# A change to a kernel

A Trainium2 kernel in raw Bass. Each change is traced through the code before it is run; then its result is given, and at the end why.

## The inputs

The reference program's inputs, by name, type and shape:

~~~text
x: float32 [4, 256, 256]
ctx_2048: float32 [4, 256, 256]
L0_ffn_router_weight: float32 [16, 256]
L0_ffn_router_bias: float32 [16]
L0_ffn_gate_up_proj: float32 [16, 256, 512]
L0_ffn_gate_up_proj_bias: float32 [16, 512]
L0_ffn_down_proj: float32 [16, 256, 256]
L0_ffn_down_proj_bias: float32 [16, 256]
~~~

## The kernel

This version passes the check below. Parts that the changes do not touch are left out, as marked.

~~~python
import math
from contextlib import ExitStack
import concourse.bass as bass
from concourse import mybir
# ... lines 5 to 10 stand in the diff
ACT = mybir.ActivationFunctionType
AX = mybir.AxisListType
P = 128
# ... lines 14 to 17 left out
TOP_K = 4
WARM_UP = 36
def xattn_moe(nc, x, ctx_in, w_router, b_router, w_gu, b_gu, w_dn, b_dn, score_dram, out):
    B, S, D = x.shape
    E = w_router.shape[0]
    H = 16
    HD = D // H
    PAIRS = H // 2
    T = B * S
    NT = T // P
    TB = S // P
    KD = D // P
    F = w_dn.shape[1]
    FD = F // P
    SC = 1.0 / HD ** 0.5
    ST = 64
    UNITS = 6
    W = KD * 2 * F + FD * D
    NB = T * TOP_K // P + E - 1
    NB_PAD = NB + NB % 2
    XG = 6
    ST_RING, P_RING = 4, 12
# ... lines 40 to 42 left out
    with ExitStack() as es:
        def sb(name, shape, dt=F32):
            return es.enter_context(nc.sbuf_tensor(name, shape, dt))
        def sem(name):
            return es.enter_context(nc.semaphore(name))
        ps = es.enter_context(nc.psum_tensor("ps", [P, 8, 512], F32))
        SCORE, WORK, PVB = (0, 1, 2, 3), (4, 5, 6), 7
# ... lines 50 to 52 left out
        iota_c = sb("iota_c", [P, P])
        tok_id = sb("tok_id", [P, NT])
        pad_id = sb("pad_id", [P, 1])
        row_i = sb("row_i", [P, 1], I32)
# ... lines 57 to 67 stand in the diff
        stacks = w_all[:, 10:16, :].rearrange("p e n -> p (e n)")
        half_st = 2 * TB * H * ST
        q_stack = stacks[:, 0:half_st].rearrange("p (a t h c) -> p a t h c", a=2, t=TB, h=H).bitcast(F32R)
        k_stack = stacks[:, half_st:2 * half_st].rearrange("p (a t h c) -> p a t h c", a=2, t=TB, h=H).bitcast(F32R)
        raw_b = w_all[:, 5, 0:2 * F + D]
# ... lines 73 to 75 left out
        y_ext = sb("y_ext", [P, NT, D + E])
# ... lines 77 to 83 left out
        q_t = sb("q_t", [P, 2, PAIRS, S], F32R)
        k_t = sb("k_t", [P, 2, PAIRS, S], F32R)
        v_aug = sb("v_aug", [P, 2, TB, H, 32])
        neg_max = sb("neg_max", [P, 2, TB, 2, 2, 4])
        max_t = stacks[0:PAIRS, 2 * half_st:E * W - 10 * W].rearrange("p (a h s) -> p a h s", a=2, h=2).bitcast(F32R)
# ... lines 89 to 96 stand in the diff
        bias_w = sb("bias_w", [P, 2 * F + D], BF16)
        bias_1 = sb("bias_1", [P, 2 * F + D], BF16)
        logits = sb("logits", [P, NT, E])
# ... lines 100 to 112 stand in the diff
        low_i = sb("low_i", [P, NT * TOP_K], I32)
# ... lines 114 to 121 stand in the diff
        slots_t = sb("slots_t", [P, P], F32R)
        pad_f = sb("pad_f", [P, NB_PAD])
# ... lines 124 to 137 left out
        x_in = [sem(f"x_in{b}") for b in range(B)]
        ctx_dma = [sem(f"ctx_in{b}") for b in range(B)]
        small_in = sem("small_in")
        bias_in = sem("bias_in")
# ... lines 142 to 147 stand in the diff
        dve_step = sem("dve_step")
        var_ready = sem("var_ready")
# ... lines 150 to 157 left out
        work_full = sem("work_full")
        work_act = sem("work_act")
        work_dve = sem("work_dve")
        max_rows = [[sem(f"max_rows{p}{h}") for h in range(2)] for p in range(2)]
        st_full = sem("st_full")
        exp_done = sem("exp_done")
        sel_done = sem("sel_done")
        pv_done = sem("pv_done")
# ... lines 166 to 168 left out
        raw_b_zero = sem("raw_b_zero")
        ffn_consts = sem("ffn_consts")
        tables_ready = sem("tables_ready")
        bias_ready = sem("bias_ready")
        zero_rows = sem("zero_rows")
# ... lines 174 to 176 left out
        tope_ready = sem("tope_ready")
        mask_ready = sem("mask_ready")
        mask_rep_ready = sem("mask_rep_ready")
        score_ready = sem("score_ready")
        y_out = sem("y_out")
        rank_full = sem("rank_full")
        count_full = sem("count_full")
        vblk_ready = sem("vblk_ready")
        vblk_hot_ready = sem("vblk_hot_ready")
# ... lines 186 to 189 left out
        slots_full = sem("slots_full")
# ... lines 191 to 194 left out
        x_got = [sem(f"x_got{r}") for r in range(XG)]
# ... lines 196 to 214 left out
        def slot(b):
            def of(kind, batch, numbers):
                return [(kind, batch, n) for n in numbers]
            old = b - 1
            if b + 1 < B:
                new = b + 1
                order = [("T", new, (0, 1, 2)), ("V", old, (4,)), ("T", new, (3, 4, 5)), ("V", old, (5,)),
                         ("S", b, (0,)), ("V", old, (6,)), ("T", new, (6,)), ("V", old, (7,)),
                         ("X", new, (0, 1)), ("S", b, (1,)), ("X", new, (2, 3)), ("S", b, (2,)),
                         ("O", old, (0, 1)), ("X", new, (4, 5)), ("T", new, (7,)), ("S", b, (3, 4)),
# ... lines 225 to 242 stand in the diff
        def x_use(n):
            half, n = n // 6, n % 6
# ... lines 245 to 247 left out
            return 1, n % 2, 4 * half + 2 * (n // 2), 2, S
        def st_unit(i):
# ... lines 250 to 256 stand in the diff
        emptied = []
        n_act = n_dve = 0
        for kind, b, n in uses:
# ... lines 260 to 270 left out
        bank_of, before = [], []
        last_use = {}
        free, preamble = WORK + SCORE, None
        for u in steps + late:
            if u[0] == "S" and preamble is None:
                free, preamble = WORK, dict(last_use)
            if u in slot_of:
                bank = min(free, key=lambda k: last_use.get(k, -1))
# ... lines 279 to 281 left out
        def work_bank(use):
            return bank_of[slot_of[use]]
# ... lines 284 to 307 left out
        def pairs_of(part):
            lo, hi = PARTS[part]
            return range(lo * TOP_K, hi * TOP_K)
        block = es.enter_context(nc.Block())
        @block.sync
        def _(sp):
            def load_weights(e, done):
                sp.dma_start(w_all[:, e, 0:KD * 2 * F].rearrange("p (k n) -> p k n", k=KD),
                             w_gu[e].rearrange("(k p) n -> p k n", p=P)).then_inc(done, 16)
                sp.dma_start(w_all[:, e, KD * 2 * F:W].rearrange("p (k n) -> p k n", k=FD),
                             w_dn[e].rearrange("(k p) n -> p k n", p=P)).then_inc(done, 16)
# ... lines 319 to 328 left out
            for b in range(B):
                for half in range(2):
                    sp.wait_ge(*emptied[slot_of[("M", b, half)]])
                    for s in range(2):
                        sp.dma_start(q_t[64 * s + 32:64 * s + 33, b % 2, 4 * half:4 * half + 4, :].bitcast(F32),
                                     max_t[4 * s:4 * s + 4, b % 2, half, :].bitcast(F32)
                                     ).then_inc(max_rows[b % 2][half], 16)
                    if b == 0 and half == 1:
                        sp.wait_ge(raw_b_zero, 1)
# ... lines 338 to 350 stand in the diff
                        sp.dma_start(acc[0][T:T + P, :], zeros[:, 0:D]).then_inc(acc_in, 16)
                        sp.dma_start(acc[1].rearrange("(t p) d -> p t d", p=P),
                                     zeros[:, 0:D].unsqueeze(1).to_broadcast([P, NT + 1, D])).then_inc(acc_in, 16)
# ... lines 354 to 360 stand in the diff
                sp.dma_start(acc[0][b * S:(b + 1) * S, :].rearrange("(t p) d -> p t d", p=P),
                             x_tok[:, TB * b:TB * b + TB, :]).then_inc(acc_in, 16)
            def y_rows(part):
                lo, hi = PARTS[part]
                sp.wait_ge(y_ready, hi)
                sp.wait_ge(score_ready, part + 1)
                sp.dma_start(y_dram[lo * P:hi * P, :].rearrange("(t p) d -> p t d", p=P),
                             y_ext[:, lo:hi, :]).then_inc(y_out, 16)
# ... lines 369 to 380 stand in the diff
                for j in range(4):
                    sp.dma_start(parts[:, s, 2 * j:2 * j + 2, :],
                                 acc[s][2 * j * P:(2 * j + 2) * P, :].rearrange("(t p) d -> p t d", p=P)
                                 ).then_inc(back[j], 16)
            for j in range(4):
                sp.wait_ge(sum_ready, j + 1)
# ... lines 387 to 390 left out
        def _(pool):
            done = [0]
            def step(ins):
                done[0] += 1
                ins.then_inc(pool_step, 1)
            def settle():
                pool.wait_ge(pool_step, done[0])
            step(pool.memset(ident[:, :], 0.0))
            settle()
            pool.affine_select(out=ident[:, :], in_=ident[:, :], compare_op=ALU.not_equal, fill=1.0, base=0,
                               pattern=[[-1, P]], channel_multiplier=1).then_inc(consts, 1)
            step(pool.memset(neg_half[:, :], -0.5))
            def rsqrt(b, which):
                pool.wait_ge(var_ready, B * which + b + 1)
                t = slice(TB * b, TB * b + TB)
                pool.tensor_tensor(rstd[:, which, t], var_eps[:, which, t], neg_half[:, :], ALU.pow
                                   ).then_inc(rstd_ready, 1)
            def stack_pads(par):
# ... lines 409 to 415 stand in the diff
                par = b % 2
                pool.wait_ge(stack_hi, 2 * b + 2)
# ... lines 418 to 423 left out
            def values(b):
# ... lines 425 to 427 left out
                for t in range(TB):
                    pool.tensor_scalar(v_aug[:, b % 2, t, :, 0:HD],
                                       ctx_tok[:, TB * b + t, :].rearrange("p (h d) -> p h d", h=H),
                                       1.0, 1.0, ALU.mult, ALU.mult).then_inc(v_ready, 1)
            def select(u):
                pool.wait_ge(exp_done, u + 1)
                w, n = (S, 2) if u % UNITS < 4 else (P, 4)
                blk = prob[:, u % P_RING, :].rearrange("p (h q) -> p h q", q=w)[:, :, 0:P]
# ... lines 436 to 442 stand in the diff
                          allow_small_or_imprecise_dtypes=True).then_inc(ffn_consts, 1)
# ... lines 444 to 475 stand in the diff
            step(pool.memset(mask_diag[:, :, :], 0.0))
            settle()
            pool.affine_select(out=ident_b[:, :], in_=ident_b[:, :], compare_op=ALU.not_equal, fill=1.0, base=0,
                               pattern=[[-1, P]], channel_multiplier=1).then_inc(consts, 1)
            pool.affine_select(out=mask_diag[:, :, :], in_=mask_diag[:, :, :], compare_op=ALU.is_ge, fill=NEG,
                               base=0, pattern=[[0, 4], [-1, P]], channel_multiplier=1).then_inc(consts, 1)
            for b in range(1, B):
                rsqrt(b, 0)
            pool.memset(v_aug[:, :, :, :, HD:32].rearrange("p a t h c -> p (a t h) c"), 0.0).then_inc(v_pads, 1)
# ... lines 485 to 495 stand in the diff
                    u = 2 * UNITS * b + 2 * n
# ... lines 497 to 501 left out
                        rsqrt(b - 1, 1)
# ... lines 503 to 516 stand in the diff
                                        ).then_inc(x_got[i % XG], 16)
# ... lines 518 to 534 left out
        def _(act):
# ... lines 536 to 549 left out
            def keys_out(b, n):
                t, half, _ = t_use(n)
# ... lines 552 to 558 left out
            def exp_unit(u):
# ... lines 560 to 562 left out
                act.activation(prob[:, u % P_RING, :], ps[:, u % ST_RING, :], ACT.Exp,
                               scale=SC).then_inc(exp_done, 1)
            def output_t(b, s2):
                act.wait_ge(pv_done, 2 * b + s2 + 1)
                if b >= 1:
                    act.wait_ge(work_full, slot_of[("O", b - 1, TB - 1)] + 1)
                act.activation(o_t[:, 2 * s2:2 * s2 + 2, :], ps[:, PVB, :].rearrange("p (g q) -> p g q", g=2),
# ... lines 570 to 589 stand in the diff
                    exp_unit(2 * UNITS * b + 2 * n + 1)
                    if n == 2 and b + 2 < B:
# ... lines 592 to 638 left out
        def _(dve):
            done = [0]
            def step(ins):
                done[0] += 1
                ins.then_inc(dve_step, 1)
            def settle():
                dve.wait_ge(dve_step, done[0])
            def row_stats(i):
                step(dve.bn_stats(stats[:, i, :], x_tok[:, i, :]))
            def variance(b, which):
                settle()
                for i in range(TB * b, TB * b + TB):
                    step(dve.bn_aggr(mv[:, i, :], stats[:, i, :]))
                settle()
                t = slice(TB * b, TB * b + TB)
                dve.tensor_scalar(var_eps[:, which, t], mv[:, t, 1], EPS, None, ALU.add).then_inc(var_ready, 1)
# ... lines 655 to 683 left out
            def attn_out(b):
# ... lines 685 to 692 left out
                settle()
                for t in range(TB):
# ... lines 695 to 700 stand in the diff
                    dve.tensor_tensor(x_tok[:, i, :], x_tok[:, i, :], attn[:, t, :], ALU.add).then_inc(x1_ready, 1)
                dve.wait_ge(x1_ready, TB * (b + 1))
                for t in range(TB):
                    row_stats(TB * b + t)
# ... lines 705 to 713 stand in the diff
                step(dve.tensor_copy(wr_t[:, :, 0:E], wr_ps))
                settle()
# ... lines 716 to 743 stand in the diff
                u = ("L", part, 0)
                if part == 0:
                    dve.wait_ge(small_in, 32)
                dve.wait_ge(work_full, slot_of[u] + 1)
                lg = ps[:, work_bank(u), 0:m * 2 * E].rearrange("p (t c) -> p t c", t=m)
                step(dve.tensor_tensor(logits[:, t, :], lg[:, :, 0:E],
                                       br_sb[:, :].unsqueeze(1).to_broadcast([P, m, E]), ALU.add))
                settle()
                dve.tensor_tensor(logits[:, t, :], lg[:, :, E:2 * E], logits[:, t, :], ALU.add
                                  ).then_inc(work_dve, 1)
# ... lines 754 to 768 stand in the diff
                settle()
                dve.tensor_reduce(mask[:, t, :], onehot[:, tk, :].rearrange("p (t k) e -> p t e k", k=TOP_K),
                                  AX.X, ALU.max).then_inc(mask_ready, 1)
            def router_scores(part):
# ... lines 773 to 806 stand in the diff
                settle()
# ... lines 808 to 819 stand in the diff
                settle()
# ... lines 821 to 848 left out
            for kind, b, n in steps:
                if kind == "T" and t_use(n)[2] == 0:
                    if not by_act(n):
# ... lines 852 to 870 stand in the diff
                    if n == 5 and b >= 1:
                        tokens(b - 1)
# ... lines 873 to 889 stand in the diff
            def gate_out(i):
# ... lines 891 to 919 left out
        def _(pe):
            def claim(use):
                i = slot_of[use]
                if before[i] is not None:
                    pe.wait_ge(*emptied[before[i]])
# ... lines 925 to 931 stand in the diff
                bank = claim(("T", b, n))
# ... lines 933 to 939 left out
            def row_scores(b, n):
# ... lines 941 to 944 left out
                if n % 6 == 0:
# ... lines 946 to 952 stand in the diff
                        pe.matmul(ps[:, banks[s], j * keys:(j + 1) * keys],
                                  q_t[rows, b % 2, p0 + j, t * P:(t + 1) * P],
# ... lines 955 to 960 left out
            def maxima_t(b, half):
                bank = claim(("M", b, half))
# ... lines 963 to 1010 left out
            def output(b, t):
                bank = claim(("O", b, t))
# ... lines 1013 to 1016 left out
            def tokens_t(b):
                bank = claim(("Y", b, 0))
# ... lines 1019 to 1023 left out
                tr.then_inc(work_full, 1)
            def router_logits(part):
                lo, hi = PARTS[part]
                bank = claim(("L", part, 0))
                pe.wait_ge(*emptied[slot_of[("Y", (hi - 1) // TB, 0)]])
                for i in range(lo, hi):
# ... lines 1030 to 1056 stand in the diff
                mm.then_inc(count_full, 1)
            def places():
# ... lines 1059 to 1066 stand in the diff
                if part == len(PARTS) - 1:
                    mm.then_inc(slots_full, 1)
            def block_slots():
                pe.wait_ge(pick_ready, 1)
                pe.wait_ge(tables_ready, 1)
# ... lines 1072 to 1083 left out
            for kind, b, n in steps:
# ... lines 1085 to 1100 left out
                elif kind == "R":
                    ranks(b)
            router_logits(1)
# ... lines 1104 to 1112 stand in the diff
            block_slots()
            def x_turn(i):
                pe.wait_ge(x_got[i % XG], 16 * (i // XG + 1))
# ... lines 1116 to 1119 left out
            def gate_up(i):
                if i == 0:
                    pe.wait_ge(bias_ready, 1)
                    pe.wait_ge(w_early, 6 * 32)
# ... lines 1124 to 1134 stand in the diff
                    mm = pe.matmul(o, x_t[:, i % 3, k, :],
                                   w_all[:, bass.ds(e, 1), k * 2 * F:(k + 1) * 2 * F].rearrange("p a n -> p (a n)"),
                                   start=False, stop=(k == KD - 1))
                mm.then_inc(gu_done, 1)
# ... lines 1139 to 1143 left out
                tr.then_inc(ht_full, 1)
            def down(i):
# ... lines 1146 to 1152 stand in the diff
                    at = KD * 2 * F + f * D
                    mm = pe.matmul(o, hid_t[:, i % 2, f, :],
                                   w_all[:, bass.ds(e, 1), at:at + D].rearrange("p a n -> p (a n)"),
                                   start=False, stop=(f == FD - 1))
                mm.then_inc(dn_done, 1)
# ... lines 1158 to 1171 left out
def kernel(**inputs):
# ... lines 1173 to 1178 left out
    for name in _INS:
        a = _np.ascontiguousarray(inputs[name])
        arrays[f"in_{name}_dram"] = a
        args.append(nc.dram_tensor(f"in_{name}_dram", a.shape, _mybir.dt.from_np(a.dtype), kind="ExternalInput").ap())
# ... lines 1183 to 1188 left out
~~~

## The check

Each version is built for the chip and then run in the instruction-level simulator with its race detector on. The run must end, and the outputs must be finite and agree with the reference within bounds. A version can fail by a data race, a semaphore race, a deadlock, NaN or inf, wrong values, a read of memory that it has not written, or a refusal by the build. The simulator fills memory that was never written with NaN and refuses most reads of bytes that still belong to an earlier tile. The race detector takes semaphore waits and drains, with what follows from them, as order. Queue order serves between TensorE's matmuls and transposes, except in the row-tile case below; on another engine it does not order a compute instruction's write after an earlier compute instruction's read, whatever the distance. It also counts as data races, when nothing orders them, two engines on one PSUM bank and 32-partition quadrant, reads included; two matmuls from different row tiles of one tiling mode into one bank and quadrant; and two Pool instructions in which different Q7 cores both read or both write the same 16 partitions, the cores being counted from each operand's start partition. A wait on an engine's compute instruction covers its earlier compute instructions. Most reads of SBUF or PSUM bytes last written under another tensor's name are refused, padding included.

## Change 1, to the kernel above

~~~diff
--- before.py
+++ after.py
@@ -5,6 +5,7 @@
 F32 = mybir.dt.float32
 F32R = mybir.dt.float32r
 BF16 = mybir.dt.bfloat16
+F16 = mybir.dt.float16
 U32 = mybir.dt.uint32
 I32 = mybir.dt.int32
 ALU = mybir.AluOpType
@@ -57,11 +58,13 @@
         row_e = sb("row_e", [P, 1], I32)
         row_j = sb("row_j", [P, 1], I32)
         row_0 = sb("row_0", [P, 1])
+        row_f = sb("row_f", [P, 1])
         row_thr = sb("row_thr", [P, 1])
         expert_of = sb("expert_of", [P, P], F32R)
         before_b = sb("before_b", [P, P], BF16)
         ones_b = sb("ones_b", [P, P], BF16)
-        sel_e = sb("sel_e", [P, E, P], BF16)
+        sel_e = sb("sel_e", [P, E], BF16)
+        iota_h = sb("iota_h", [P, P], F16)
         zeros = sb("zeros", [P, D + E])
         w_all = sb("w_all", [P, E, W])
         prob = w_all[:, 6:10, :].rearrange("p e (a n) -> p (e a) n", n=512)
@@ -89,8 +92,8 @@
         o_t = sb("o_t", [P, 4, S])
         r_den = sb("r_den", [P, TB, H])
         attn = sb("attn", [P, TB, D])
-        y_hi = sb("y_hi", [P, KD, T], F32R)
-        y_lo = sb("y_lo", [P, KD, T], F32R)
+        y_hi = sb("y_hi", [P, KD, 2, S], F32R)
+        y_lo = sb("y_lo", [P, KD, 2, S], F32R)
         wr_sb = w_all[0:E, 4, 0:D]
         br_sb = sb("br_sb", [P, E])
         wr_t = sb("wr_t", [P, KD, 2 * E], F32R)
@@ -100,13 +103,12 @@
         top8 = sb("top8", [P, NT, 8])
         idx8 = sb("idx8", [P, NT, 8], U32)
         idx_f = sb("idx_f", [P, NT, TOP_K])
-        top_d = sb("top_d", [P, NT, TOP_K])
-        top_e = sb("top_e", [P, NT, TOP_K])
+        logit_d = sb("logit_d", [P, NT, E])
+        logit_e = sb("logit_e", [P, NT, E])
         top_s = sb("top_s", [P, NT])
         top_r = sb("top_r", [P, NT])
-        top_w = sb("top_w", [P, NT, TOP_K])
         onehot = sb("onehot", [P, NT * TOP_K, E])
-        onehot_w = attn.rearrange("p t d -> p (t d)").rearrange("p (j e) -> p j e", e=E)
+        picked = sb("picked", [P, NT * TOP_K, E])
         mask = sb("mask", [P, NT, E], BF16)
         mask_rep = sb("mask_rep", [P, NT, E, 8], BF16)
         rank_i = sb("rank_i", [P, NT * TOP_K], I32)
@@ -114,8 +116,8 @@
         high_i = sb("high_i", [P, NT * TOP_K], I32)
         low_f = sb("low_f", [P, NT * TOP_K])
         vblk_f = sb("vblk_f", [P, NT * TOP_K])
-        low_hot = q_t.rearrange("p a b (c n) -> p (a b c) n", n=P)
-        vblk_hot = k_t.rearrange("p a b (c n) -> p (a b c) n", n=P)
+        low_hot = stacks[:, 4 * W:4 * W + NT * TOP_K * P // 2].bitcast(F16).rearrange("p (j n) -> p j n", n=P)
+        vblk_hot = sb("vblk_hot", [P, NT * TOP_K, P], F16)
         live_b = sb("live_b", [P, 1], BF16)
         live_f = sb("live_f", [P, 1])
         pick = sb("pick", [P, NB_PAD], F32R)
@@ -142,6 +144,7 @@
         w_early = sem("w_early")
         w_mid = sem("w_mid")
         w_late = sem("w_late")
+        w_last = sem("w_last")
         v_pads = sem("v_pads")
         consts = sem("consts")
         pool_step = sem("pool_step")
@@ -225,18 +228,23 @@
                          ("X", new, (6, 7)), ("V", b, (0,)), ("M", new, (0,)), ("X", new, (8, 9)),
                          ("V", b, (1,)), ("X", new, (10, 11)), ("S", b, (5,)), ("V", b, (2, 3)),
                          ("M", new, (1,))]
+                if b == 0:
+                    order.remove(("T", new, (3, 4, 5)))
+                    order[1:1] = [("M", b, (1,)), ("T", new, (3, 4, 5))]
+                if b == 2:
+                    order.append(("Y", 0, (0,)))
             else:
-                order = [("Y", 0, (0,)), ("S", b, (0,)), ("V", old, (4, 5, 6, 7)), ("Y", 1, (0,)),
-                         ("S", b, (1,)), ("O", old, (0, 1)), ("S", b, (2, 3)), ("L", 0, (0,)), ("S", b, (4,)),
-                         ("V", b, (0,)), ("S", b, (5,)), ("V", b, (1, 2, 3, 4)), ("Y", 2, (0,)),
-                         ("V", b, (5, 6, 7)), ("R", 0, (0,)), ("O", b, (0, 1))]
+                order = [("S", b, (0,)), ("V", old, (4, 5, 6, 7)), ("Y", 1, (0,)),
+                         ("S", b, (1,)), ("O", old, (0, 1)), ("L", 0, (0,)), ("S", b, (2, 3, 4)),
+                         ("V", b, (0,)), ("S", b, (5,)), ("V", b, (1, 2, 3)), ("R", 0, (0,)), ("V", b, (4,)),
+                         ("Y", 2, (0,)), ("V", b, (5, 6, 7)), ("O", b, (0, 1))]
             return [u for kind, batch, numbers in order if batch >= 0 for u in of(kind, batch, numbers)]
         first = (("T", (0, 1, 2, 3, 4, 5)), ("X", (0, 1)), ("T", (6,)), ("X", (2, 3)), ("T", (7,)),
-                 ("X", (4, 5, 6, 7, 8, 9, 10, 11)), ("M", (0, 1)))
+                 ("X", (4, 5, 6, 7, 8, 9, 10, 11)), ("M", (0,)))
         steps = [(kind, 0, n) for kind, numbers in first for n in numbers]
         for b in range(B):
             steps += [u for u in slot(b) if u not in steps]
-        late = [("L", 1, 0), ("Y", B - 1, 0), ("L", 2, 0)]
+        late = [("L", 1, 0), ("Y", B - 1, 0), ("R", 1, 0), ("L", 2, 0), ("R", 2, 0)]
         PARTS = [(0, NT // 2), (NT // 2, NT - TB), (NT - TB, NT)]
         def t_use(n):
             return (n // 2) % 2, n // 4, n % 2
@@ -250,7 +258,7 @@
             if i < 4:
                 return i % 2, 2 * (i // 2), 2, 0, 0
             return i % 2, 0, 4, 1, P
-        uses = [u for u in steps + late if u[0] in "TXMOYL"]
+        uses = [u for u in steps + late if u[0] in "TXMOYLR"]
         slot_of = {u: i for i, u in enumerate(uses)}
         def by_act(n):
             return t_use(n)[2] == 1 or n == 0
@@ -338,13 +346,14 @@
                         for j in range(3):
                             sp.dma_start(raw_b[32 * j:32 * j + E, 0:2 * F], b_gu[:, :]).then_inc(bias_in, 16)
                             sp.dma_start(raw_b[32 * j:32 * j + E, 2 * F:2 * F + D], b_dn[:, :]).then_inc(bias_in, 16)
-                    if b < 2:
+                    if 2 * b + half < 3:
                         e = 2 + 2 * b + half
                         if e == 4:
                             sp.wait_ge(small_t, 1)
-                        if e == 5:
-                            sp.wait_ge(bias_ready, 1)
                         load_weights(e, w_early)
+                    if b == B - 1 and half == 0:
+                        sp.wait_ge(bias_ready, 1)
+                        load_weights(5, w_early)
                     if b == 2 and half == 0:
                         sp.wait_ge(zero_rows, 1)
                         sp.dma_start(y_dram[T:T + P, :], zeros[:, :]).then_inc(y_out, 16)
@@ -354,7 +363,7 @@
             sp.wait_ge(work_full, slot_of[("T", B - 1, 7)] + 1)
             for half in range(2):
                 sp.wait_ge(max_rows[1][half], 64)
-            for e in range(10, 16):
+            for e in range(10, 14):
                 load_weights(e, w_late)
             def x1_out(b):
                 sp.wait_ge(x1_ready, TB * (b + 1))
@@ -369,12 +378,16 @@
             for b in range(B - 1):
                 x1_out(b)
             y_rows(0)
+            sp.wait_ge(pv_done, 2 * B)
+            for e in range(6, 10):
+                load_weights(e, w_mid)
             x1_out(B - 1)
             y_rows(1)
             y_rows(2)
-            sp.wait_ge(pv_done, 2 * B)
-            for e in range(6, 10):
-                load_weights(e, w_mid)
+            sp.wait_ge(slots_full, 1)
+            sp.wait_ge(x_got[3], 16)
+            for e in range(14, 16):
+                load_weights(e, w_last)
             sp.wait_ge(dn_done, NB)
             for s in (1, 0):
                 sp.wait_ge(added[s], 16 * ((NB + 1 - s) // 2))
@@ -409,7 +422,7 @@
                 for t in range(TB):
                     pool.memset(q_stack[:, par, t, :, 32:48].bitcast(F32), 0.0).then_inc(consts, 1)
                     pool.memset(k_stack[:, par, t, :, 32:48].bitcast(F32), 0.0).then_inc(consts, 1)
-                pool.wait_ge(consts, (1, 9)[par] + 2 * TB)
+                pool.wait_ge(consts, (1, 7)[par] + 2 * TB)
                 for t in range(TB):
                     pool.memset(k_stack[:, par, t, :, 32:33].bitcast(F32), 1.0).then_inc(consts, 1)
             def dup(b):
@@ -436,7 +449,6 @@
                 pool.affine_select(out=blk, in_=blk, compare_op=ALU.is_ge, fill=0.0, base=0,
                                    pattern=[[0, n], [1, P]], channel_multiplier=-1).then_inc(sel_done, 1)
             def ffn_tables():
-                pool.memset(raw_b[:, :], 0.0).then_inc(raw_b_zero, 1)
                 pool.iota(iota_c[:, :], pattern=[[1, P]], base=0, channel_multiplier=0,
                           allow_small_or_imprecise_dtypes=True).then_inc(ffn_consts, 1)
                 pool.iota(tok_id[:, :], pattern=[[P, NT]], base=1, channel_multiplier=1,
@@ -444,32 +456,34 @@
                 pool.iota(pad_id[:, :], pattern=[[0, 1]], base=T + 1, channel_multiplier=1,
                           allow_small_or_imprecise_dtypes=True).then_inc(ffn_consts, 1)
                 pool.iota(row_i[:, :], pattern=[[0, 1]], base=0, channel_multiplier=1).then_inc(ffn_consts, 1)
-                pool.memset(zeros[:, :], 0.0).then_inc(zero_rows, 1)
                 pool.memset(ones_b[:, :], 1.0).then_inc(ffn_consts, 1)
-                pool.memset(bias_w[:, :], 0.0).then_inc(ffn_consts, 1)
                 step(pool.memset(before_b[:, :], 0.0))
-                step(pool.memset(sel_e[:, :, :], 0.0))
+                step(pool.memset(sel_e[:, :], 0.0))
+            def ffn_selects():
                 settle()
                 pool.affine_select(out=before_b[:, :], in_=before_b[:, :], compare_op=ALU.is_ge, fill=1.0, base=0,
                                    pattern=[[-1, P]], channel_multiplier=1).then_inc(ffn_consts, 1)
                 for row in (0, 32, 64):
                     settle()
-                    step(pool.affine_select(out=sel_e[:, :, :], in_=sel_e[:, :, :], compare_op=ALU.not_equal,
-                                            fill=1.0, base=-row, pattern=[[-1, E], [0, P]], channel_multiplier=1))
+                    step(pool.affine_select(out=sel_e[:, :], in_=sel_e[:, :], compare_op=ALU.not_equal,
+                                            fill=1.0, base=-row, pattern=[[-1, E]], channel_multiplier=1))
+                settle()
+                pool.memset(bias_w[:, :], 0.0).then_inc(ffn_consts, 1)
+                pool.memset(zeros[:, :], 0.0).then_inc(zero_rows, 1)
             def counted(part):
                 lo, hi = PARTS[part]
                 pool.wait_ge(mask_ready, part + 1)
                 pool.tensor_copy(mask_rep[:, lo:hi, :, :],
                                  mask[:, lo:hi, :].unsqueeze(3).to_broadcast([P, hi - lo, E, 8])
                                  ).then_inc(mask_rep_ready, 1)
-            def hot_blocks(part):
+            def hot_blocks(part, pairs):
                 pool.wait_ge(vblk_ready, part + 1)
-                pool.wait_ge(st_full, 2 * UNITS * B)
-                for j in pairs_of(part):
-                    ins = pool.tensor_scalar(vblk_hot[:, j, :], iota_c[:, :], vblk_f[:, j:j + 1], None, ALU.is_equal)
-                ins.then_inc(vblk_hot_ready, 1)
+                for j in pairs:
+                    pool.tensor_scalar(vblk_hot[:, j, :], iota_h[:, :], vblk_f[:, j:j + 1], None, ALU.is_equal
+                                       ).then_inc(vblk_hot_ready, 1)
             stack_pads(0)
-            settle()
+            ffn_tables()
+            stack_pads(1)
             rsqrt(0, 0)
             dup(0)
             step(pool.memset(ident_b[:, :], 0.0))
@@ -485,11 +499,11 @@
             pool.wait_ge(v_pads, 1)
             pool.memset(v_aug[:, :, :, :, HD:HD + 1].rearrange("p a t h c -> p (a t h) c"), 1.0
                         ).then_inc(v_pads, 1)
-            stack_pads(1)
             dup(1)
             stack_low(pool, 1)
             values(0)
-            ffn_tables()
+            pool.memset(raw_b[:, :], 0.0).then_inc(raw_b_zero, 1)
+            ffn_selects()
             values(1)
             for kind, b, n in steps:
                 if kind == "S":
@@ -503,14 +517,14 @@
                     if n == 2 and b + 2 < B:
                         dup(b + 2)
                         stack_low(pool, b + 2)
-                if kind == "L":
-                    counted(b)
+            counted(0)
+            hot_blocks(0, pairs_of(0)[:8])
             rsqrt(B - 1, 1)
             counted(1)
-            hot_blocks(0)
-            hot_blocks(1)
+            hot_blocks(0, pairs_of(0)[8:])
+            hot_blocks(1, pairs_of(1))
             counted(2)
-            hot_blocks(2)
+            hot_blocks(2, pairs_of(2)[:4])
             def gather(i):
                 pool.indirect_dma_start(out=xg[:, i % XG, :], out_offset=None, in_=y_dram[:, :],
                                         in_offset=bass.IndirectOffsetOnAxis(ap=slot_tok[:, i:i + 1], axis=0)
@@ -570,20 +584,22 @@
                                ACT.Copy).then_inc(o_evac, 1)
             def tokens_high(b):
                 act.wait_ge(work_full, slot_of[("Y", b, 0)] + 1)
-                act.activation(y_hi[:, :, b * S:(b + 1) * S],
+                if b >= 2:
+                    act.wait_ge(work_full, slot_of[("L", 0, 0)] + 1)
+                act.activation(y_hi[:, :, b % 2, :],
                                ps[:, work_bank(("Y", b, 0)), :].rearrange("p (k s) -> p k s", k=KD), ACT.Copy
                                ).then_inc(yhi_ready, 1)
             def top_exp(part):
                 lo, hi = PARTS[part]
                 act.wait_ge(topd_ready, part + 1)
-                act.activation(top_e[:, lo:hi, :], top_d[:, lo:hi, :], ACT.Exp).then_inc(tope_ready, 1)
+                act.activation(logit_e[:, lo:hi, :], logit_d[:, lo:hi, :], ACT.Exp).then_inc(tope_ready, 1)
             stack_high(0)
             for kind, b, n in steps:
                 if kind == "T" and by_act(n) and t_use(n)[2] == 0:
                     queries_out(act, b, n)
                 elif kind == "T" and by_act(n):
                     keys_out(b, n)
-                    if b == 0 and n == 7:
+                    if b == 0 and n == 5:
                         stack_high(1)
                 elif kind == "S":
                     exp_unit(2 * UNITS * b + 2 * n)
@@ -695,6 +711,7 @@
                     dve.tensor_tensor(attn[:, t, :].rearrange("p (h d) -> p h d", h=H), banks[t][:, :, 0:HD],
                                       r_den[:, t, :].unsqueeze(2).to_broadcast([P, H, HD]), ALU.mult
                                       ).then_inc(work_dve, 1)
+            def x1_rows(b):
                 for t in range(TB):
                     i = TB * b + t
                     dve.wait_ge(*emptied[slot_of[("O", b, t)]])
@@ -705,9 +722,8 @@
             def tokens_low(b):
                 u = ("Y", b, 0)
                 dve.wait_ge(yhi_ready, b + 1)
-                cols = slice(b * S, (b + 1) * S)
-                dve.tensor_tensor(y_lo[:, :, cols], ps[:, work_bank(u), :].rearrange("p (k s) -> p k s", k=KD),
-                                  y_hi[:, :, cols].bitcast(F32), ALU.subtract).then_inc(work_dve, 1)
+                dve.tensor_tensor(y_lo[:, :, b % 2, :], ps[:, work_bank(u), :].rearrange("p (k s) -> p k s", k=KD),
+                                  y_hi[:, :, b % 2, :].bitcast(F32), ALU.subtract).then_inc(work_dve, 1)
             def small_weights():
                 dve.wait_ge(small_t, 1)
                 wr_ps = ps[:, 7, 0:KD * E].rearrange("p (k e) -> p k e", k=KD)
@@ -716,28 +732,32 @@
                 dve.tensor_tensor(wr_t[:, :, E:2 * E], wr_ps, wr_t[:, :, 0:E].bitcast(F32), ALU.subtract
                                   ).then_inc(small_done, 1)
             def block_tables():
-                dve.wait_ge(ffn_consts, 7)
+                dve.wait_ge(ffn_consts, 5)
+                step(dve.tensor_copy(iota_h[:, :], iota_c[:, :]))
                 step(dve.tensor_scalar(row_j[:, :], row_i[:, :], 7, None, ALU.bitwise_and))
                 step(dve.tensor_scalar(row_e[:, :], row_i[:, :], 3, None, ALU.logical_shift_right))
                 settle()
                 step(dve.tensor_scalar(row_0[:, :], row_j[:, :], 0.0, None, ALU.is_equal))
-                dve.tensor_copy(expert_of[:, :], row_e[:, :].to_broadcast([P, P])).then_inc(tables_ready, 1)
-                settle()
+                step(dve.tensor_copy(row_f[:, :], row_e[:, :]))
+                settle()
+                dve.tensor_copy(expert_of[:, :], row_f[:, :].to_broadcast([P, P])).then_inc(tables_ready, 1)
                 step(dve.scalar_tensor_tensor(row_thr[:, :], row_j[:, :], float(P), row_0[:, :], ALU.mult,
                                               ALU.subtract))
-            def bias_parts():
+            def bias_high():
                 dve.wait_ge(bias_in, 96)
+                dve.wait_ge(ffn_consts, 7)
                 step(dve.tensor_copy(bias_1[:, :], raw_b[:, :]))
                 settle()
                 step(dve.tensor_copy(bias_w[0:32, :], bias_1[0:32, :]))
                 step(dve.tensor_tensor(mid_b[:, :], raw_b[:, :], bias_1[:, :], ALU.subtract))
+            def bias_low():
                 settle()
                 step(dve.tensor_copy(bias_1[:, :], mid_b[:, :]))
                 settle()
                 step(dve.tensor_copy(bias_w[32:64, :], bias_1[32:64, :]))
                 dve.tensor_tensor(bias_w[64:96, :], mid_b[64:96, :], bias_1[64:96, :], ALU.subtract
                                   ).then_inc(bias_ready, 1)
-            def router_top(part):
+            def router_logit(part):
                 lo, hi = PARTS[part]
                 m = hi - lo
                 t = slice(lo, hi)
@@ -754,15 +774,19 @@
                 dve.wait_ge(*emptied[slot_of[u]])
                 for i in range(lo, hi):
                     step(dve.max(top8[:, i, :], logits[:, i, :]))
-                settle()
-                dve.tensor_tensor(top_d[:, t, :], top8[:, t, 0:TOP_K], top8[:, t, 0:1].to_broadcast([P, m, TOP_K]),
+            def router_top(part):
+                lo, hi = PARTS[part]
+                m = hi - lo
+                t = slice(lo, hi)
+                tk = slice(lo * TOP_K, hi * TOP_K)
+                settle()
+                dve.tensor_tensor(logit_d[:, t, :], logits[:, t, :], top8[:, t, 0:1].to_broadcast([P, m, E]),
                                   ALU.subtract).then_inc(topd_ready, 1)
                 for i in range(lo, hi):
                     step(dve.max_index(idx8[:, i, :], top8[:, i, :], logits[:, i, :]))
                 settle()
                 step(dve.tensor_copy(idx_f[:, t, :], idx8[:, t, 0:TOP_K]))
                 settle()
-                tk = slice(lo * TOP_K, hi * TOP_K)
                 step(dve.tensor_tensor(onehot[:, tk, :], iota_c[:, 0:E].unsqueeze(1).to_broadcast([P, m * TOP_K, E]),
                                        idx_f[:, t, :].rearrange("p t k -> p (t k)").unsqueeze(2)
                                        .to_broadcast([P, m * TOP_K, E]), ALU.is_equal))
@@ -773,34 +797,30 @@
                 lo, hi = PARTS[part]
                 m = hi - lo
                 t = slice(lo, hi)
-                tk = slice(lo * TOP_K, hi * TOP_K)
                 dve.wait_ge(tope_ready, part + 1)
-                step(dve.tensor_reduce(top_s[:, t], top_e[:, t, :], AX.X, ALU.add))
+                dve.wait_ge(mask_ready, part + 1)
+                step(dve.tensor_tensor(logit_d[:, t, :], logit_e[:, t, :], mask[:, t, :], ALU.mult))
+                settle()
+                step(dve.tensor_reduce(top_s[:, t], logit_d[:, t, :], AX.X, ALU.add))
                 settle()
                 step(dve.reciprocal(top_r[:, t], top_s[:, t]))
                 settle()
-                step(dve.tensor_tensor(top_w[:, t, :], top_e[:, t, :],
-                                       top_r[:, t].unsqueeze(2).to_broadcast([P, m, TOP_K]), ALU.mult))
-                settle()
-                step(dve.tensor_tensor(onehot_w[:, tk, :], onehot[:, tk, :],
-                                       top_w[:, t, :].rearrange("p t k -> p (t k)").unsqueeze(2)
-                                       .to_broadcast([P, m * TOP_K, E]), ALU.mult))
-                settle()
-                dve.tensor_reduce(y_ext[:, t, D:D + E], onehot_w[:, tk, :].rearrange("p (t k) e -> p t e k", k=TOP_K),
-                                  AX.X, ALU.add).then_inc(score_ready, 1)
-            def slots_of(part):
+                dve.tensor_tensor(y_ext[:, t, D:D + E], logit_d[:, t, :],
+                                  top_r[:, t].unsqueeze(2).to_broadcast([P, m, E]), ALU.mult).then_inc(score_ready, 1)
+            def places(part):
                 lo, hi = PARTS[part]
                 m = hi - lo
                 t = slice(lo, hi)
                 tk = slice(lo * TOP_K, hi * TOP_K)
-                dve.wait_ge(rank_full, part + 1)
-                dve.wait_ge(score_ready, part + 1)
-                ranks = ps[:, part % 2, lo * E:hi * E].rearrange("p (t e) -> p t e", e=E)
-                step(dve.tensor_tensor(onehot_w[:, tk, :].rearrange("p (t k) e -> p t k e", k=TOP_K),
-                                       onehot[:, tk, :].rearrange("p (t k) e -> p t k e", k=TOP_K),
-                                       ranks.unsqueeze(2).to_broadcast([P, m, TOP_K, E]), ALU.mult))
-                settle()
-                step(dve.tensor_reduce(rank_i[:, tk], onehot_w[:, tk, :], AX.X, ALU.max))
+                u = ("R", part, 0)
+                dve.wait_ge(work_full, slot_of[u] + 1)
+                settle()
+                ranks = ps[:, work_bank(u), 0:m * E].rearrange("p (t e) -> p t e", e=E)
+                dve.tensor_tensor(picked[:, tk, :].rearrange("p (t k) e -> p t k e", k=TOP_K),
+                                  onehot[:, tk, :].rearrange("p (t k) e -> p t k e", k=TOP_K),
+                                  ranks.unsqueeze(2).to_broadcast([P, m, TOP_K, E]), ALU.mult).then_inc(work_dve, 1)
+                dve.wait_ge(*emptied[slot_of[u]])
+                step(dve.tensor_reduce(rank_i[:, tk], picked[:, tk, :], AX.X, ALU.max))
                 settle()
                 step(dve.tensor_scalar(high_i[:, tk], rank_i[:, tk], 7, None, ALU.logical_shift_right))
                 step(dve.tensor_scalar(low_i[:, tk], rank_i[:, tk], P - 1, None, ALU.bitwise_and))
@@ -808,12 +828,19 @@
                 dve.scalar_tensor_tensor(vblk_f[:, tk], idx_f[:, t, :].rearrange("p t k -> p (t k)"), 8.0,
                                          high_i[:, tk], ALU.mult, ALU.add).then_inc(vblk_ready, 1)
                 step(dve.tensor_copy(low_f[:, tk], low_i[:, tk]))
-                settle()
-                dve.wait_ge(st_full, 2 * UNITS * B)
+            def hot_lows(part):
+                settle()
+                if part == 0:
+                    dve.wait_ge(work_full, slot_of[("T", B - 1, 7)] + 1)
                 for j in pairs_of(part):
-                    ins = dve.tensor_scalar(low_hot[:, j, :], iota_c[:, :], low_f[:, j:j + 1],
+                    ins = dve.tensor_scalar(low_hot[:, j, :], iota_h[:, :], low_f[:, j:j + 1],
                                             tok_id[:, j // TOP_K:j // TOP_K + 1], ALU.is_equal, ALU.mult)
                 ins.then_inc(low_hot_ready, 1)
+            def hot_highs(part, pairs):
+                dve.wait_ge(vblk_ready, part + 1)
+                for j in pairs:
+                    dve.tensor_scalar(vblk_hot[:, j, :], iota_h[:, :], vblk_f[:, j:j + 1], None, ALU.is_equal
+                                      ).then_inc(vblk_hot_ready, 1)
             def live_blocks():
                 dve.wait_ge(count_full, 1)
                 step(dve.tensor_scalar(live_f[:, :], ps[:, 3, 0:1], row_thr[:, :], None, ALU.is_gt))
@@ -852,19 +879,26 @@
                         queries_out(dve, b, n)
                     if b == 0 and n == 2:
                         queries(1)
+                    if b == 2 and n == 4:
+                        bias_high()
+                    if b == 3 and n == 4:
+                        bias_low()
                 elif kind == "X":
                     row_max(b, n)
+                    if b >= 2 and n == 5:
+                        x1_rows(b - 2)
+                    if b >= 2 and n == 7:
+                        variance(b - 2, 1)
                 elif kind == "M":
                     max_rows_t(b, n)
                     if b == 0 and n == 1:
                         small_weights()
-                    if b == 1 and n == 0:
                         block_tables()
-                    if b == 1 and n == 1:
-                        bias_parts()
                 elif kind == "O" and n == TB - 1:
                     attn_out(b)
-                    variance(b, 1)
+                    if b >= 2:
+                        x1_rows(b)
+                        variance(b, 1)
                 elif kind == "S":
                     if n == 2 and b + 2 < B:
                         queries(b + 2)
@@ -873,17 +907,25 @@
                 elif kind == "Y":
                     tokens_low(b)
                 elif kind == "L":
+                    router_logit(b)
                     router_top(b)
                     router_scores(b)
+                elif kind == "R":
+                    places(b)
+                    hot_lows(b)
+            router_logit(1)
             tokens(B - 1)
             router_top(1)
             tokens_low(B - 1)
+            places(1)
+            router_logit(2)
+            router_top(2)
             router_scores(1)
-            slots_of(0)
-            slots_of(1)
-            router_top(2)
             router_scores(2)
-            slots_of(2)
+            places(2)
+            hot_lows(1)
+            hot_lows(2)
+            hot_highs(2, pairs_of(2)[4:])
             live_blocks()
             picks()
             slot_tokens()
@@ -925,7 +967,7 @@
                 return work_bank(use)
             def stacks_t(b, n):
                 if n == 0:
-                    pe.wait_ge(consts, (7, 15)[b % 2])
+                    pe.wait_ge(consts, (7, 13)[b % 2])
                     pe.wait_ge(stack_lo, 2 * b + 2)
                     pe.wait_ge(stack_dup, 2 * b + 2)
                 t, half, which = t_use(n)
@@ -946,7 +988,7 @@
                     for m in range(4):
                         pe.wait_ge(*emptied[slot_of[("T", b, 4 * (n // 6) + m)]])
                 if n == 0:
-                    pe.wait_ge(consts, 9)
+                    pe.wait_ge(consts, 15)
                 for j in range(np_):
                     for s in range(2):
                         rows = slice(64 * s, 64 * s + 64)
@@ -1030,27 +1072,26 @@
                     for k in range(KD):
                         for half in (y_hi, y_lo):
                             mm = pe.matmul(ps[:, bank, (i - lo) * 2 * E:(i - lo + 1) * 2 * E],
-                                           half[:, k, i * P:(i + 1) * P], wr_t[:, k, :],
+                                           half[:, k, (i // TB) % 2, (i % TB) * P:(i % TB + 1) * P], wr_t[:, k, :],
                                            start=(k == 0 and half is y_hi), stop=(k == KD - 1 and half is y_lo))
                 mm.then_inc(work_full, 1)
             def ranks(part):
                 lo, hi = PARTS[part]
-                pe.wait_ge(exp_done, 2 * UNITS * B)
+                bank = claim(("R", part, 0))
                 pe.wait_ge(mask_ready, part + 1)
                 if part == 0:
-                    pe.wait_ge(ffn_consts, 7)
-                if part == 2:
-                    pe.wait_ge(vblk_ready, 1)
-                mm = pe.matmul(ps[:, part % 2, lo * E:hi * E], before_b[:, :], mask[:, lo:hi, :].rearrange("p t e -> p (t e)"),
+                    pe.wait_ge(ffn_consts, 6)
+                mm = pe.matmul(ps[:, bank, 0:(hi - lo) * E], before_b[:, :], mask[:, lo:hi, :].rearrange("p t e -> p (t e)"),
                                start=True, stop=True, skip_group_check=True)
                 for t in range(hi - 1):
                     at = max(t + 1, lo)
-                    mm = pe.matmul(ps[:, part % 2, at * E:hi * E].rearrange("p (t e) -> p t e", e=E), ones_b[:, :],
+                    mm = pe.matmul(ps[:, bank, (at - lo) * E:(hi - lo) * E].rearrange("p (t e) -> p t e", e=E), ones_b[:, :],
                                    mask[:, t, :].unsqueeze(1).to_broadcast([P, hi - at, E]),
                                    start=False, stop=True, skip_group_check=True)
-                mm.then_inc(rank_full, 1)
+                mm.then_inc(work_full, 1)
             def counts():
                 pe.wait_ge(mask_rep_ready, len(PARTS))
+                pe.wait_ge(exp_done, 2 * UNITS * B)
                 for t in range(NT):
                     mm = pe.matmul(ps[:, 3, 0:1], mask_rep[:, t, :, :].rearrange("p e j -> p (e j)"), ones_b[:, 0:1],
                                    start=(t == 0), stop=(t == NT - 1))
@@ -1059,8 +1100,10 @@
                 pe.wait_ge(live_ready, 1)
                 pe.matmul(ps[:, 3, 8:9], before_b[:, :], live_b[:, :], start=True, stop=True).then_inc(place_full, 1)
             def slots(part):
-                pe.wait_ge(vblk_hot_ready, part + 1)
+                pe.wait_ge(vblk_hot_ready, PARTS[part][1] * TOP_K)
                 pe.wait_ge(low_hot_ready, part + 1)
+                if part == 0:
+                    pe.wait_ge(exp_done, 2 * UNITS * B)
                 for j in pairs_of(part):
                     mm = pe.matmul(ps[:, 2, 0:P], vblk_hot[:, j, :], low_hot[:, j, :], start=(j == 0),
                                    stop=(j == NT * TOP_K - 1))
@@ -1104,9 +1147,9 @@
             tokens_t(B - 1)
             ranks(1)
             router_logits(2)
+            slots(0)
             ranks(2)
             counts()
-            slots(0)
             places()
             slots(1)
             slots(2)
@@ -1124,11 +1167,13 @@
                 if i == 6:
                     pe.wait_ge(w_mid, 4 * 32)
                 if i == 10:
-                    pe.wait_ge(w_late, 6 * 32)
+                    pe.wait_ge(w_late, 4 * 32)
+                if i == 14:
+                    pe.wait_ge(w_last, 2 * 32)
                 e = pe.value_load(block_e[0:1, i:i + 1], min_val=0, max_val=E - 1)
                 fwait(pe, u_ready, i - 1)
                 o = ps[:, i % 2, :]
-                pe.matmul(o, sel_e[:, bass.ds(e, 1), :].rearrange("p a n -> p (a n)"), bias_w[:, 0:2 * F],
+                pe.matmul(o, sel_e[:, bass.ds(e, 1)].to_broadcast([P, P]), bias_w[:, 0:2 * F],
                           start=True, stop=False)
                 pe.wait_ge(xt_ready, i + 1)
                 for k in range(KD):
@@ -1146,7 +1191,7 @@
                 e = pe.value_load(block_e[0:1, i:i + 1], min_val=0, max_val=E - 1)
                 fwait(pe, o_ready, i - 1)
                 o = ps[:, 6 + i % 2, 0:D]
-                pe.matmul(o, sel_e[:, bass.ds(e, 1), :].rearrange("p a n -> p (a n)"), bias_w[:, 2 * F:2 * F + D],
+                pe.matmul(o, sel_e[:, bass.ds(e, 1)].to_broadcast([P, P]), bias_w[:, 2 * F:2 * F + D],
                           start=True, stop=False)
                 pe.wait_ge(ht_ready, i + 1)
                 for f in range(FD):
~~~

### Trace

1. Inventory in diff order.
- F16 alias; new `row_f`, `iota_h`; `sel_e` shrinks to [P, E].
- `y_hi`/`y_lo` become two-batch rings.
- `top_d/top_e/top_w` give way to `logit_d/logit_e`; `onehot_w` (alias of `attn`) gives way to `picked`.
- `low_hot` moves into `stacks`, and `vblk_hot` becomes its own F16 tensor.
- New semaphore `w_last`.
- `slot`: M(0,1), Y0, L0, R0 move; `late` gains R1, R2; `uses` gains "R".
- SP: expert 5 late, experts 10..13 on `w_late`, 6..9 earlier, 14..15 on `w_last`.
- Pool: `ffn_tables` early, `stack_pads(1)` early, `ffn_selects` split off, `hot_blocks` split.
- ACT: `tokens_high` waits for L0; exp over all logits; `stack_high(1)` at n == 5.
- DVE: `x1_rows`, `bias_high/low`, `router_logit`, `places`, `hot_lows`, `hot_highs`.
- PE: const counts, `ranks` in WORK banks, `slots` thresholds, broadcast `sel_e`.

2. Sizes. The printed shapes give B=4, S=256, D=256, TB=2, NT=8, E=16, KD=2. `E * W - 10 * W` must hold max_t's 1024 elements after 8192, so W=1536. `vblk_hot` adds 8 KiB and `picked` 2 KiB; the y rings save 8 KiB and `sel_e` nearly 4 KiB. Space shrinks, so no sum is needed.

3. Does `low_hot` hit live bytes? It covers stacks elements 6144..8191. `k_stack` is 4096..8191, parity 1 being 6144..8191, and `max_t` starts at 8192. DVE first waits `work_full, slot_of[("T", B - 1, 7)] + 1`, after PE's last read of parity 1. All lies under `w_all`, so the name is unchanged. Experts 10..13 fill 0..6143, disjoint; 14 and 15 wait for `slots_full`, after PE's last `low_hot` read. That closes both directions.

4. F16 exactness: `tok_id` reaches 1024, `iota_h` 127, and `vblk_f` is at most 127 for live pairs. Every integer to 2048 is exact in fp16. Both pointer scalars in `hot_lows` are fp32, the shared dtype the Trainium skill's page on DVE scalar operands requires.

5. `consts`. ident gives 1; parity 0 pads give 5, ones give 7; `stack_pads(1)` gives 11, waits 7+4=11, ones give 13; ident_b and mask_diag give 15. `stacks_t` waits (7, 13) and `row_scores` 15: all agree. The removed `settle()` had ordered neg_half before rsqrt; the wait on consts 5 now covers that earlier memset.

6. `ffn_consts`: four iotas and ones_b make 5; before_b makes 6; bias_w makes 7. `block_tables` waits 5 and uses iota_c and row_i; `ranks` waits 6; `bias_high` waits 7. The last `sel_e` select is settled before bias_w's memset, so 7 covers it, and `bias_ready` passes it to PE. `sel_e[:, bass.ds(e, 1)].to_broadcast([P, P])` has column step 0, inside the weight-load step range on the TensorE page; a bf16 start needs only 2-byte alignment.

7. Slot order and work counts. For b=0 the order is T(1,0..2), M(0,1), T(1,3..5), then the rest; `order.remove` runs before the insert, so no duplicate stays. `work_dve` must follow `uses`. Late uses are L1, Y3, R1, L2, R2; DVE runs `router_logit(1)`, `tokens_low(3)`, `places(1)`, `router_logit(2)`, `places(2)`; PE issues in that order too. They match.

8. Could early T(1,0..2) block M(0,1)? They need `dup(1)` and `stack_low`, which follow `queries(1)` at T(0,2) and `stack_high(1)` at T(0,5). None needs M(0,1). The SP bias load needs `raw_b_zero`, which Pool gives after values(0). No cycle shows.

9. Delayed `x1_rows`/`variance`. Batch 0's attn_out runs at O(0,1), `x1_rows(0)` at X(2,5), variance at X(2,7), and `tokens(0)` at S(1,5), later in that slot. `attn_out(1)` overwrites `attn` in slot 2, after the `x1_ready` wait. Pool's `rsqrt(0,1)` may stall inside S(1,n); the PE work before X(2,7) needs from Pool only what is already issued, batch 0's selects among it. Closed.

10. y rings. Batch 2 overwrites parity 0; ACT waits for L0, whose matmuls wait on Y1's emptied count, covering both DVE reads. DVE's y_lo write follows `yhi_ready`, so it inherits that order. Tile i maps to `(i // TB) % 2`, `i % TB`: tile 5 is parity 0, offset 128. Right.

11. Weights. `w_early` gets experts 2,3,4 in the loop and 5 at b=3 after `bias_ready`; the loads of 0 and 1 are not shown. DVE reaches `bias_low` at T(3,4), before M(3,0), so SP's wait resolves. Each expert has a live block (`row_thr` is -1 at j=0), so block i's expert is at most i and the waits at 6, 10, 14 suffice. `x_got[3]` cannot depend on `w_last`. `mid_b`'s definition is left out, and its life now runs to T(3,4); nothing printed decides that.

12. `vblk_hot_ready` now has two incrementing engines: Pool 8, 8, 8, 4 and DVE 4, total 32. Thresholds are 16, 24, 32. Could DVE's four stand in for Pool's? For 16: DVE's `hot_highs` follows `places(2)`, which needs PE's `ranks(2)`, issued after `slots(0)`. Ordered.

13. For 24: the value could be Pool 20 plus DVE 4. PE however runs `counts()` first, with `mask_rep_ready` at 3; `counted(2)` stands behind `hot_blocks(1, ...)` on Pool, so all 24 Pool writes are covered. `places()` waits `live_ready`, behind `hot_highs`, so DVE's four are also earlier. The wait finds at least 28 and orders nothing new. Data is safe; a detector that objects to mixed increments by themselves is the remaining doubt. The 32 needs every increment.

14. Router. `logit_d` is read by ACT before `tope_ready`, then overwritten after that wait; masked exp over its sum equals the old top-4 weights. `picked` slices are disjoint by part. `ranks` rebases columns to `(at - lo) * E`, and DVE reads 0:m*E of the same bank. Consistent.

15. PSUM. `slots(0)` opens bank 2 after all exps; counts and places use bank 3, so the group's bits survive. R banks go through `claim`, and `places` increments `work_dve` after the read.

16. Forecast: no fault is established, so a pass is expected. The riskiest new access is PE's `vblk_hot` read in `slots(1)`, closed by `pe.wait_ge(mask_rep_ready, len(PARTS))`; the mixed semaphore and the unseen `mid_b` limit confidence.

Verdict before the run: it passes the check (chance of passing: 71 in 100).

### Result

The version passed the check. It also gave the right result on a Trainium2 chip.

## Why change 1 passed

A near version deadlocked:

~~~text
DeadlockException: Deadlock detected!
simulate(): machine quiescent with 26 timeline(s) still parked — deadlock:
  core 0 I-200: parked on SemWait { wait: SyncWait { sync_type: semaphore, id: 115, ant_name: Some("consts"), wait_mode: sem_ge_imm, wait_value: Some(13), wait_reg: None }, receive_overhead_ns: 35 }
  core 0 I-2317: parked on SemWait { wait: SyncWait { sync_type: semaphore, id: 119, ant_name: Some("rstd_ready"), wait_mode: sem_ge_imm, wait_value: Some(1), wait_reg: None }, receive_overhead_ns: 7 }
[cut]
~~~

From that version to this one:

~~~diff
--- before.py
+++ after.py
@@ -423,5 +423,5 @@
                     pool.memset(q_stack[:, par, t, :, 32:48].bitcast(F32), 0.0).then_inc(consts, 1)
                     pool.memset(k_stack[:, par, t, :, 32:48].bitcast(F32), 0.0).then_inc(consts, 1)
-                pool.wait_ge(consts, (1, 9)[par] + 2 * TB)
+                pool.wait_ge(consts, (1, 7)[par] + 2 * TB)
                 for t in range(TB):
                     pool.memset(k_stack[:, par, t, :, 32:33].bitcast(F32), 1.0).then_inc(consts, 1)
@@ -968,5 +968,5 @@
             def stacks_t(b, n):
                 if n == 0:
-                    pe.wait_ge(consts, (7, 15)[b % 2])
+                    pe.wait_ge(consts, (7, 13)[b % 2])
                     pe.wait_ge(stack_lo, 2 * b + 2)
                     pe.wait_ge(stack_dup, 2 * b + 2)
@@ -989,5 +989,5 @@
                         pe.wait_ge(*emptied[slot_of[("T", b, 4 * (n // 6) + m)]])
                 if n == 0:
-                    pe.wait_ge(consts, 9)
+                    pe.wait_ge(consts, 15)
                 for j in range(np_):
                     for s in range(2):
~~~

The move that could most easily have broken is `stack_pads(1)`, now ahead of the `ident_b` and `mask_diag` selects on Pool. `pool.wait_ge(consts, (1, 7)[par] + 2 * TB)` keeps Pool from waiting for itself there. `pe.wait_ge(consts, 15)` in `row_scores` goes with it, since a count of 9 no longer covers the two selects.

Recount with TB = 2. The `ident` select brings `consts` to 1. Parity 0 adds four memsets, making 5, which meets 1 + 4; its two ones-memsets make 7. Parity 1 adds four memsets, making 11, which meets 7 + 4; two more make 13. Only afterwards do the two selects make 15.

The near version kept 9, the count that held when those two selects came first. Its wait is therefore 9 + 4 = 13 while only 11 increments precede it. The next two would come from the ones-memsets behind that same wait, and the two selects that the 9 had counted stand later still. Pool issues in order, so Pool waits for itself. The message shows this: I-200 is parked on `consts` with `wait_value: Some(13)`. I-2317, parked on `rstd_ready` for 1, is likely a consumer of `rsqrt(0, 0)`, which Pool issues only after `stack_pads(1)`; the message does not name its engine.

The deciding rule comes from the code: a wait must not exceed the increments that can happen before it.

The trace in hindsight. The forecast was right. Step 5 decided it: it counted 11 before the wait, "waits 7+4=11", then 13 and 15, which is the count the near version got wrong. Step 16 named the `vblk_hot` read as the riskiest access instead of this wait. The pass in the simulator settles step 13's doubt about two engines incrementing `vblk_hot_ready`: the checker accepts it here. Step 11 left `mid_b`'s definition open because its line is left out; the pass shows no conflict there in the simulator, and the chip run gave the right result. Steps 8 and 11 also lean on lines not printed for the dup, stack and early weight code.

To carry over. When a block that increments a shared semaphore moves ahead of other incrementers on the same engine, recount every absolute threshold on it, first the wait inside the moved block itself.
